# Set-up phase of a raw-Bass graph-attention kernel: order of the Vector and Scalar engines' reads of the transposed-input PSUM banks

A Trainium2 kernel in raw Bass, reviewed for correctness before it was run.

## The reference

~~~python
import numpy as np
import jax
import jax.numpy as jnp
def _softmax(x, axis=-1):
    return jax.nn.softmax(x, axis=axis)
def _gelu(x):
    return jax.nn.gelu(x, approximate=True)
def _silu(x):
    return jax.nn.silu(x)
def _sigmoid(x):
    return jax.nn.sigmoid(x)
def _layernorm(x, axis=-1, eps=1e-05):
    m = jnp.mean(x, axis=axis, keepdims=True)
    v = jnp.var(x, axis=axis, keepdims=True)
    return (x - m) / jnp.sqrt(v + eps)
def _scatter_add(tgt, idx, src, axis=0):
    return tgt.at[idx].add(src)
def _segment_sum(src, seg, n):
    return jax.ops.segment_sum(src, seg, n)
kernel_name = 'mk_adj_resnorm_d1_adj_r2_442dab'
def setup_inputs(seed: int=0):
    np.random.seed(seed)
    _w = jnp.asarray
    def _rec_inputs():
        import jax
        import jax.numpy as jnp
        _gk = jax.random.key(seed)
        x = -9.806e-05 + 1 * jax.random.normal(jax.random.fold_in(_gk, 1), (4096, 128), jnp.float32)
        _a = jax.random.bernoulli(jax.random.fold_in(_gk, 2), 0.000976562, (4096, 4096))
        _a = jnp.logical_or(_a, jnp.swapaxes(_a, -1, -2))
        _a = jnp.logical_or(_a, jnp.eye(4096, dtype=bool))
        adj = _a.astype(jnp.int32)
        return (x, adj)
    x, adj = _rec_inputs()
    def _L0_gnn_setup():
        import jax, jax.numpy as jnp
        import numpy as np
        NEG_INF = -9000000000000000.0
        LEAKY_SLOPE = 0.2
        key = jax.random.key(seed)
        k1, k2, k3, k4 = jax.random.split(key, 4)
        N, dim = (2048, 128)
        hidden = jax.random.normal(k1, (N, dim), dtype=jnp.float32)
        adj = jax.random.randint(k2, (N, N), 0, 5)
        W = jax.random.normal(k3, (4, dim), dtype=jnp.float32) * (1.0 / np.sqrt(dim))
        b = jax.random.normal(k4, (4,), dtype=jnp.float32) * 0.01
        return {'hidden': hidden, 'adj': adj, 'W': W, 'b': b}
    _L0_gnn_all = _L0_gnn_setup()
    _L0_gnn_in = {k: v for k, v in _L0_gnn_all.items() if k in ('W', 'b')}
    del _L0_gnn_all
    return {'x': x, 'adj': adj, 'L0_gnn_W': _L0_gnn_in['W'], 'L0_gnn_b': _L0_gnn_in['b']}
def reference(x, adj, L0_gnn_W, L0_gnn_b):
    import jax
    import jax.numpy as jnp
    def _L0_gnn_ref(hidden, adj, W, b):
        import jax, jax.numpy as jnp
        import numpy as np
        NEG_INF = -9000000000000000.0
        LEAKY_SLOPE = 0.2
        hw = hidden[None, :, :] * W[:, None, :]
        e = jnp.einsum('knd,md->knm', hw, hidden) + b[:, None, None]
        e = jax.nn.leaky_relu(e, negative_slope=LEAKY_SLOPE)
        neg = jnp.asarray(NEG_INF, dtype=e.dtype)
        alpha = jnp.where(adj == 1, e[0], neg)
        alpha = jnp.where(adj == 2, e[1], alpha)
        alpha = jnp.where(adj == 3, e[2], alpha)
        alpha = jnp.where(adj == 4, e[3], alpha)
        alpha = jax.nn.softmax(alpha, axis=-1)
        return alpha @ hidden
    x = _layernorm(x + _L0_gnn_ref(x, adj, L0_gnn_W, L0_gnn_b), axis=-1)
    return x
_drawn_inputs = setup_inputs
def setup_inputs(seed=0):
    import zlib
    import numpy as np
    out = dict(_drawn_inputs(seed))
    spreads = {}
    factors = {'L0_gnn_b': 50.318}
    for name, (base, spread) in spreads.items():
        noise = np.random.default_rng([zlib.crc32(name.encode()), seed]).standard_normal(out[name].shape)
        drawn = base * np.exp(spread * noise) if base else spread * noise
        out[name] = jnp.asarray(drawn.astype(out[name].dtype))
    for name, factor in factors.items():
        out[name] = (out[name] * factor).astype(out[name].dtype)
    return out
~~~

## The kernel before

This version failed with a data race:

~~~text
PsumBankConflict: PSUM bank conflict (core 0): DVE READ(work_ps) and the earlier Activation READ(work_ps) both use PSUM bank 4, partitions 0-31, and nothing orders them: the earlier instruction is Activation instruction #5 and engine DVE is only synchronized with Activation instructions through #4. Two engines may not access one 2048-byte PSUM bank within the same 32-partition quadrant at the same time, reads included and whether or not their bytes overlap (here partitions 0-127 on Activation and 0-127 on DVE): the bank is one single-ported RAM per partition and the hardware does not arbitrate. On trn2 the NEFF runs to completion and NRT reports TRAINIUM_NC_ERROR_TYPE_PSUM_COLLISION (NRT_EXEC_COMPLETED_WITH_ERR, code 1004), a colliding read can return corrupted data and a colliding Activation or DVE write is mostly dropped; measured for every pairing of a PE write, an Activation read or write and a DVE read or write in one block, clean across quadrants and across banks. Order the two with a semaphore wait, or put them on different banks. (neuron-cc's scheduler fences such pairs, in a pass concourse does not run; Tile serializes the accesses to each PSUM bank.)
Prior Instruction I-1815 : ACT Activation wait:S[bias_ready]>=2 out=[dt.float16@xwT_hi_set:[[4096, 128], [1, 128]]] in=[dt.float32@work_ps_set:[[2048, 128], [1, 128]], 0, dt.float32@w_scaled_set:[[1, 128], [1, 1]], 0] func=ActivationFunctionType.Copy  update:S[xwT_hi_begun]++1
[cut]
~~~

~~~python
import concourse.bass as bass
from concourse import mybir
from contextlib import ExitStack
P = 128
BANK = 512
SLOPE = 0.2
EPS = 1e-5
NEG = -9000000000000000.0
BIG = 2.0 ** 63
X_SCALE = 16.0
XW_SCALE = 64.0
PROB_SCALE = 4096.0
SCORE_SCALE = X_SCALE * XW_SCALE
PAD = 2.0 ** -20
TINY_SUM = 1e-30
FLAG_SCORE = 1e15
FLAG_PART = 32768.0
UNITS = 8
def graph_attention(nc, x_d, adj_d, w_d, b_d, out_d):
    f32, f16, bf16, i32 = mybir.dt.float32, mybir.dt.float16, mybir.dt.bfloat16, mybir.dt.int32
    ALU, ACT, AX = mybir.AluOpType, mybir.ActivationFunctionType, mybir.AxisListType
    N, D = x_d.shape
    HEADS = w_d.shape[0]
    TILES = N // P
    PAIRS = TILES // 2
    HALF = 2 * BANK
    QUARTERS = N // HALF
    BLOCKS = BANK // P
    assert D == P and N == UNITS * BANK and QUARTERS * 2 == UNITS
    x_rows = x_d.rearrange("(t p) d -> p t d", p=P)
    adj_tiles = adj_d.rearrange("(t p) m -> p t m", p=P)
    out_tiles = out_d.rearrange("(t p) d -> p t d", p=P)
    ctx = ExitStack()
    with ctx:
        def sb(name, shape, dt):
            return ctx.enter_context(nc.sbuf_tensor(name, shape, dt))
        def ps(name, shape, dt):
            return ctx.enter_context(nc.psum_tensor(name, shape, dt))
        def sem(name):
            return ctx.enter_context(nc.semaphore(name))
        x = sb("x", [P, TILES, D], f32)
        xparts = sb("xparts", [P, TILES, 2 * D], f16)
        xT_hi = sb("xT_hi", [P, N], f16)
        xT_lo = sb("xT_lo", [P, N], f16)
        xwT_hi = sb("xwT_hi", [P, N], f16)
        xwT_lo = sb("xwT_lo", [P, N], f16)
        adj = sb("adj", [P, 2, N], i32)
        mask = sb("mask", [P, 2, HALF], bf16)
        mask_last = sb("mask_last", [P, 2, HALF], bf16)
        relu = sb("relu", [P, 2, HALF], f32)
        probs = sb("probs", [P, 2, N], f32)
        probT_hi = sb("probT_hi", [P, 4, BANK], f16)
        probT_lo = sb("probT_lo", [P, 4, BANK], f16)
        ident = sb("ident", [P, P], f32)
        w_col = sb("w_col", [P, HEADS], f32)
        b_all = sb("b_all", [P, HEADS], f32)
        w_scaled = sb("w_scaled", [P, 1], f32)
        relu_bias = sb("relu_bias", [P, 1], f32)
        chunk_max = sb("chunk_max", [P, 2, QUARTERS], f32)
        row_max = sb("row_max", [P, TILES], f32)
        max_relu = sb("max_relu", [P, 2], f32)
        max_part = sb("max_part", [P, 2], f32)
        max_pad = sb("max_pad", [P, 2], f32)
        max_sum = sb("max_sum", [P, 2], f32)
        shift = sb("shift", [P, 2], f32)
        part_sum = sb("part_sum", [P, 2, QUARTERS], f32)
        scaled_sum = sb("scaled_sum", [P, 2, QUARTERS], f32)
        row_sum = sb("row_sum", [P, 2], f32)
        inv_sum = sb("inv_sum", [P, 2], f32)
        y_hi = sb("y_hi", [P, 2, D], f32)
        y = sb("y", [P, 2, D], f32)
        stats = sb("stats", [P, 2, 6], f32)
        mean_var = sb("mean_var", [P, 2, 2], f32)
        var_eps = sb("var_eps", [P, 2], f32)
        rstd = sb("rstd", [P, 2], f32)
        warm = sb("warm", [P, 1], f32)
        minus_half = sb("minus_half", [P, 1], f32)
        normed = sb("normed", [P, 2, D], f32)
        flag_parts = sb("flag_parts", [P, 2 * PAIRS + 1], f32)
        flag_scaled = sb("flag_scaled", [P, 2 * PAIRS + 1], f32)
        flag_row = sb("flag_row", [P, 1], f32)
        flag_max = sb("flag_max", [P, 1], f32)
        flag_word = sb("flag_word", [P, 1], i32)
        score_ps = ps("score_ps", [P, 2, HALF], f32)
        work_ps = ps("work_ps", [P, 4, BANK], f32)
        trans_ps = work_ps[:, 0:3, :]
        mixed_ps = work_ps[:, 3, :]
        x_loaded = [sem(f"x_loaded{c}") for c in range(QUARTERS)]
        w_loaded = sem("w_loaded")
        b_loaded = sem("b_loaded")
        cleared = sem("cleared")
        ident_ready = sem("ident_ready")
        xparts_hi = sem("xparts_hi")
        xparts_ready = sem("xparts_ready")
        xT_ready = sem("xT_ready")
        xT_hi_ready = sem("xT_hi_ready")
        xT_split = sem("xT_split")
        xwT_hi_begun = sem("xwT_hi_begun")
        xwT_begun = sem("xwT_begun")
        xwT_hi_ready = sem("xwT_hi_ready")
        xwT_split = sem("xwT_split")
        adj_begun = sem("adj_begun")
        bias_ready = sem("bias_ready")
        passed = sem("passed")
        adj_loaded = [sem(f"adj_loaded{s}") for s in range(2)]
        mask_ready = sem("mask_ready")
        mask_last_ready = sem("mask_last_ready")
        scores_ready = sem("scores_ready")
        masked_ready = sem("masked_ready")
        relu_ready = sem("relu_ready")
        leaky_ready = sem("leaky_ready")
        max_kept = sem("max_kept")
        max_part_ready = sem("max_part_ready")
        max_pad_ready = sem("max_pad_ready")
        max_relu_ready = sem("max_relu_ready")
        max_sum_ready = sem("max_sum_ready")
        shift_ready = sem("shift_ready")
        probs_ready = sem("probs_ready")
        transposed = sem("transposed")
        high_ready = sem("high_ready")
        low_ready = sem("low_ready")
        mixed = sem("mixed")
        sum_ready = sem("sum_ready")
        inv_ready = sem("inv_ready")
        y_hi_ready = sem("y_hi_ready")
        y_ready = sem("y_ready")
        stats_ready = sem("stats_ready")
        var_ready = sem("var_ready")
        eps_added = sem("eps_added")
        rstd_ready = sem("rstd_ready")
        norm_ready = sem("norm_ready")
        stored = [sem(f"stored{s}") for s in range(2)]
        flag_step = sem("flag_step")
        flag_local = sem("flag_local")
        flag_step_pool = sem("flag_step_pool")
        flag_ready = sem("flag_ready")
        g_transposed = sem("g_transposed")
        g_xT = sem("g_xT")
        g_adj = sem("g_adj")
        g_xw = sem("g_xw")
        g_scores = sem("g_scores")
        g_dve = sem("g_dve")
        g_alpha = sem("g_alpha")
        g_read = sem("g_read")
        g_probs = sem("g_probs")
        g_probT = sem("g_probT")
        g_copied = sem("g_copied")
        g_mixed = sem("g_mixed")
        g_var = sem("g_var")
        g_pool = sem("g_pool")
        g_norm = sem("g_norm")
        g_stored = sem("g_stored")
        block = ctx.enter_context(nc.Block())
        def back(r, lag):
            return (r - lag) // UNITS, (r - lag) % UNITS
        def exists(tile):
            return not isinstance(tile, int) or 0 <= tile < TILES
        def first(tile, n=1):
            return isinstance(tile, int) and tile < n
        def over_pairs(eng, pair, peeled, drained=2):
            for j in range(peeled):
                pair(j)
            with eng.Fori(peeled, PAIRS) as j:
                pair(j)
            for j in range(PAIRS, PAIRS + drained):
                pair(j)
        def set_up_ps(c):
            return work_ps[:, 2 * (c % 2):2 * (c % 2) + 2, :].rearrange("p a b -> p (a b)")
        def xw_columns(c):
            return slice(P if c == 0 else HALF * c, HALF * c + HALF)
        def in_set_up_ps(c):
            return set_up_ps(c)[:, P if c == 0 else 0:HALF]
        def settled(eng):
            eng.sem_inc(passed, 1)
        OWN_MASKS = QUARTERS - 1
        T_LAG = 12
        HI_LAG = T_LAG
        LO_LAG = T_LAG + 1
        MIX_LAG = T_LAG + 2
        EXP_LAG = 10
        @block.sync
        def _(sp):
            n = TILES // QUARTERS
            for c in range(QUARTERS):
                sp.dma_start(x[:, n * c:n * c + n, :], x_rows[:, n * c:n * c + n, :]).then_inc(x_loaded[c], 16)
                if c == 1:
                    sp.dma_start(adj[:, 0, 0:N // 2], adj_tiles[:, 0, 0:N // 2]).then_inc(adj_begun, 16)
            sp.dma_start(adj[:, 0, N // 2:N], adj_tiles[:, 0, N // 2:N]).then_inc(adj_loaded[0], 16)
            sp.dma_start(adj[:, 1, :], adj_tiles[:, 1, :]).then_inc(adj_loaded[1], 16)
            STORE_LAG = 5
            def pair(j):
                for s in range(2):
                    i = 2 * j + s
                    if exists(i) and not first(i, 2):
                        sp.wait_ge(mask_ready, OWN_MASKS * (i - 1))
                        sp.wait_ge(mask_last_ready, i - 1)
                        sp.dma_start(adj[:, s, :], adj_tiles[:, bass.ds(i, 1), :]).then_inc(adj_loaded[s], 16)
                    k = i - STORE_LAG
                    if exists(k):
                        store(k, 1 - s)
            def store(k, s):
                sp.wait_ge(norm_ready, k + 1)
                sp.dma_start(out_tiles[:, bass.ds(k, 1), :], normed[:, s, :]).then_inc(stored[s], 16)
            over_pairs(sp, pair, peeled=3, drained=3)
            for s in range(2):
                sp.wait_ge(stored[s], 16 * PAIRS)
            sp.wait_ge(flag_ready, 1)
            general = sp.value_load(flag_word[0:1, 0:1], min_val=0, max_val=1)
            with sp.If(general > 0):
                with sp.Fori(0, TILES) as t:
                    sp.dma_start(adj[:, 0, :], adj_tiles[:, bass.ds(t, 1), :]).then_inc(g_adj, 16)
                    sp.wait_ge(g_norm, t + 1)
                    sp.dma_start(out_tiles[:, bass.ds(t, 1), :], normed[:, 0, :]).then_inc(g_stored, 16)
                sp.wait_ge(g_stored, 16 * TILES)
            sp.nop()
        @block.gpsimd
        def _(pool):
            nc.gpsimd.memset(ident[:, :], 0.0).then_inc(cleared, 1)
            nc.gpsimd.memset(minus_half[:, :], -0.5).then_inc(cleared, 1)
            pool.wait_ge(cleared, 2)
            nc.gpsimd.affine_select(out=ident[:, :], in_=ident[:, :], compare_op=ALU.not_equal, fill=1.0, base=0,
                                    pattern=[[-1, P]], channel_multiplier=1).then_inc(ident_ready, 1)
            def make_mask(i, s):
                pool.wait_ge(adj_loaded[s], 8 * (i - s) + 16)
                if not first(i, 2):
                    pool.wait_ge(masked_ready, QUARTERS * i - QUARTERS)
                settled(pool)
                nc.gpsimd.tensor_scalar(mask_last[:, s, :], adj[:, s, N - HALF:N], -1.0, BIG,
                                        ALU.add, ALU.mult).then_inc(mask_last_ready, 1)
            def leaky(i, s, c):
                q = QUARTERS * i + c
                part = probs[:, s, HALF * c:HALF * c + HALF]
                pool.wait_ge(relu_ready, q + 1)
                nc.gpsimd.tensor_tensor(part, part, relu[:, c % 2, :], ALU.add).then_inc(leaky_ready, 1)
            def layer_norm(i, s):
                pool.wait_ge(var_ready, i + 1)
                settled(pool)
                nc.gpsimd.tensor_scalar(var_eps[:, s:s + 1], mean_var[:, s, 1:2], EPS, None,
                                        ALU.add).then_inc(eps_added, 1)
                pool.wait_ge(eps_added, i + 1)
                nc.gpsimd.tensor_tensor(rstd[:, s:s + 1], var_eps[:, s:s + 1], minus_half[:, :],
                                        ALU.pow).then_inc(rstd_ready, 1)
                pool.wait_ge(rstd_ready, i + 1)
                if not first(i, 2):
                    pool.wait_ge(stored[s], 8 * (i - s))
                settled(pool)
                nc.gpsimd.tensor_scalar(normed[:, s, :], y[:, s, :], mean_var[:, s, 0:1], rstd[:, s:s + 1],
                                        ALU.subtract, ALU.mult).then_inc(norm_ready, 1)
            make_mask(0, 0)
            def pair(j):
                for s in range(2):
                    i = 2 * j + s
                    for c in range(QUARTERS):
                        if exists(i):
                            leaky(i, s, c)
                        if exists(i) and c == QUARTERS - 1:
                            nc.gpsimd.tensor_copy(row_max[:, bass.ds(i, 1)],
                                                  chunk_max[:, s, QUARTERS - 1:QUARTERS]).then_inc(max_kept, 1)
                        if c == 1 and exists(i - 3):
                            layer_norm(i - 3, 1 - s)
                        if c == 1 and exists(i + 1):
                            make_mask(i + 1, 1 - s)
            for j in range(3):
                pair(j)
            with pool.Fori(3, PAIRS - 1) as j:
                pair(j)
            for j in range(PAIRS - 1, PAIRS + 1):
                pair(j)
            pool.wait_ge(flag_local, 1)
            nc.gpsimd.partition_all_reduce(flag_max[:, :], flag_row[:, :], P,
                                           bass.bass_isa.ReduceOp.max).then_inc(flag_step_pool, 1)
            pool.wait_ge(flag_step_pool, 1)
            nc.gpsimd.tensor_scalar(flag_word[:, :], flag_max[:, :], 1.0, None, ALU.is_gt).then_inc(flag_ready, 1)
            layer_norm(TILES - 1, 1)
            pool.wait_ge(flag_ready, 1)
            general = pool.value_load(flag_word[0:1, 0:1], min_val=0, max_val=1)
            with pool.If(general > 0):
                for s in range(2):
                    pool.wait_ge(stored[s], 16 * PAIRS)
                with pool.Fori(0, TILES) as t:
                    pool.wait_ge(g_var, t + 1)
                    settled(pool)
                    nc.gpsimd.tensor_scalar(var_eps[:, 0:1], mean_var[:, 0, 1:2], EPS, None,
                                            ALU.add).then_inc(g_pool, 1)
                    pool.wait_ge(g_pool, 2 * t + 1)
                    nc.gpsimd.tensor_tensor(rstd[:, 0:1], var_eps[:, 0:1], minus_half[:, :],
                                            ALU.pow).then_inc(g_pool, 1)
                    pool.wait_ge(g_pool, 2 * t + 2)
                    settled(pool)
                    nc.gpsimd.tensor_scalar(normed[:, 0, :], y[:, 0, :], mean_var[:, 0, 0:1], rstd[:, 0:1],
                                            ALU.subtract, ALU.mult).then_inc(g_norm, 1)
                    pool.wait_ge(g_stored, 16 * t + 16)
            pool.nop()
        @block.tensor
        def _(pe):
            def make_xT(c):
                pe.wait_ge(x_loaded[c], 16)
                if c >= 2:
                    pe.wait_ge(xT_split, c - 1)
                    pe.wait_ge(xwT_split, c - 1)
                for k in range(HALF // P):
                    last = nc.tensor.transpose(set_up_ps(c)[:, P * k:P * k + P], x[:, HALF // P * c + k, :],
                                               ident[:, :])
                last.then_inc(xT_ready, 1)
            pe.wait_ge(ident_ready, 1)
            make_xT(0)
            make_xT(1)
            def scores(j, r):
                off, u = back(r, 0)
                i = 2 * j + off
                if not exists(i):
                    return
                c, h = u // 2, u % 2
                if first(i) and h == 0:
                    pe.wait_ge(xT_split, c + 1)
                if u == 0 and first(i):
                    pe.wait_ge(xwT_begun, 1)
                elif u == 0 and first(i, 2):
                    pe.wait_ge(xwT_split, 1)
                if h == 0 and not (isinstance(i, int) and QUARTERS * i + c < 2):
                    pe.wait_ge(masked_ready, QUARTERS * i + c - 1)
                out = score_ps[:, c % 2, h * BANK:h * BANK + BANK]
                cols = slice(u * BANK, u * BANK + BANK)
                rows = bass.ds(P * i, P)
                nc.tensor.matmul(out, xwT_hi[:, rows], xT_hi[:, cols], start=True, stop=False)
                nc.tensor.matmul(out, xwT_hi[:, rows], xT_lo[:, cols], start=False, stop=False)
                nc.tensor.matmul(out, xwT_lo[:, rows], xT_hi[:, cols], start=False, stop=True)\
                    .then_inc(scores_ready, 1)
            def transposes(j, r):
                off, g = back(r, T_LAG)
                i = 2 * j + off
                if not exists(i):
                    return
                if g == 0 and first(i):
                    pe.wait_ge(xT_split, QUARTERS)
                    pe.wait_ge(xwT_split, QUARTERS)
                if g % 2 == 0:
                    pe.wait_ge(probs_ready, QUARTERS * i + g // 2 + 1)
                if g >= 3 or not first(i):
                    pe.wait_ge(low_ready, UNITS * i + g - (2 if g >= 3 else 4 if g == 2 else 1))
                for k in range(BLOCKS):
                    m = g * BANK + k * P
                    last = nc.tensor.transpose(trans_ps[:, g % 3, P * k:P * k + P], probs[:, off % 2, m:m + P],
                                               ident[:, :])
                last.then_inc(transposed, 1)
            def mix(j, r):
                off, g = back(r, MIX_LAG)
                i = 2 * j + off
                if not exists(i) or g == 0:
                    return
                if g == 1:
                    if first(i):
                        pe.wait_ge(xparts_ready, QUARTERS)
                    else:
                        pe.wait_ge(y_ready, i)
                    mix_unit(i, 0)
                mix_unit(i, g)
            def mix_unit(i, g):
                pe.wait_ge(low_ready, UNITS * i + g + 1)
                for k in range(BLOCKS):
                    m = g * BLOCKS + k
                    hi = probT_hi[:, g % 4, P * k:P * k + P]
                    lo = probT_lo[:, g % 4, P * k:P * k + P]
                    nc.tensor.matmul(mixed_ps[:, 0:2 * D], hi, xparts[:, m, :], start=(m == 0), stop=False,
                                     skip_group_check=True)
                    last = nc.tensor.matmul(mixed_ps[:, 0:D], lo, xparts[:, m, 0:D], start=False,
                                            stop=(m == TILES - 1), skip_group_check=True)
                last.then_inc(mixed, 1)
            def pair(j):
                for r in range(2 * UNITS):
                    scores(j, r)
                    if isinstance(j, int) and j == 0 and r in (3, 5):
                        make_xT(r // 2 + 1)
                    transposes(j, r)
                    mix(j, r)
            over_pairs(pe, pair, peeled=2)
            pe.wait_ge(flag_ready, 1)
            general = pe.value_load(flag_word[0:1, 0:1], min_val=0, max_val=1)
            with pe.If(general > 0):
                for c in range(QUARTERS):
                    if c >= 2:
                        pe.wait_ge(g_xT, c - 1)
                    for k in range(HALF // P):
                        last = nc.tensor.transpose(score_ps[:, c % 2, P * k:P * k + P],
                                                   x[:, HALF // P * c + k, :], ident[:, :])
                    last.then_inc(g_transposed, 1)
                pe.wait_ge(g_xT, QUARTERS)
                with pe.Fori(0, TILES) as t:
                    pe.wait_ge(g_xw, t + 1)
                    for n in range(HEADS * UNITS):
                        u, k = n // HEADS, n % HEADS
                        if n >= 2:
                            pe.wait_ge(g_read, HEADS * UNITS * t + n - 1)
                        nc.tensor.matmul(score_ps[:, n % 2, 0:BANK], relu[:, 0, P * k:P * k + P],
                                         probs[:, 1, u * BANK:u * BANK + BANK], start=True, stop=True)\
                            .then_inc(g_scores, 1)
                    pe.wait_ge(g_probs, t + 1)
                    for g in range(UNITS):
                        for k in range(BLOCKS):
                            m = g * BANK + k * P
                            last = nc.tensor.transpose(trans_ps[:, 0, P * k:P * k + P], probs[:, 0, m:m + P],
                                                       ident[:, :])
                        last.then_inc(g_probT, 1)
                        pe.wait_ge(g_copied, UNITS * t + g + 1)
                        for k in range(BLOCKS):
                            m = g * BLOCKS + k
                            last = nc.tensor.matmul(mixed_ps[:, 0:D], relu[:, 1, P * k:P * k + P],
                                                    x[:, m, :], start=(m == 0), stop=(m == TILES - 1))
                        last.then_inc(g_mixed, 1)
            pe.nop()
        @block.scalar
        def _(act):
            act.dma_start(w_col[:, :], w_d.rearrange("k d -> d k"), allow_slow_non_contiguous=True).then_inc(w_loaded, 16)
            act.dma_start(b_all[:, :], b_d.rearrange("(a k) -> a k", a=1).broadcast_to([P, HEADS]))\
                .then_inc(b_loaded, 16)
            act.wait_ge(cleared, 2)
            nc.scalar.activation(warm[:, :], minus_half[:, :], ACT.Exp)
            def xT_high(c):
                act.wait_ge(xT_ready, c + 1)
                nc.scalar.activation(xT_hi[:, HALF * c:HALF * c + HALF], set_up_ps(c), ACT.Copy,
                                     scale=X_SCALE).then_inc(xT_hi_ready, 1)
            def xwT_high(c):
                if c == 0:
                    act.wait_ge(xwT_begun, 1)
                else:
                    act.wait_ge(xT_split, c + 1)
                nc.scalar.activation(xwT_hi[:, xw_columns(c)], in_set_up_ps(c), ACT.Copy,
                                     scale=w_scaled[:, :]).then_inc(xwT_hi_ready, 1)
            def x_high(c):
                rows = slice(TILES // QUARTERS * c, TILES // QUARTERS * (c + 1))
                act.wait_ge(x_loaded[c], 16)
                nc.scalar.activation(xparts[:, rows, 0:D], x[:, rows, :], ACT.Copy, scale=X_SCALE)\
                    .then_inc(xparts_hi, 1)
            xT_high(0)
            act.wait_ge(bias_ready, 2)
            nc.scalar.activation(xwT_hi[:, 0:P], set_up_ps(0)[:, 0:P], ACT.Copy, scale=w_scaled[:, :])\
                .then_inc(xwT_hi_begun, 1)
            xT_high(1)
            xwT_high(0)
            x_high(0)
            x_high(1)
            xwT_high(1)
            def do_relu(j, r):
                off, u = back(r, 3)
                i = 2 * j + off
                if u % 2 or not exists(i):
                    return
                q = QUARTERS * i + u // 2
                c = u // 2
                act.wait_ge(masked_ready, q + 1)
                if not (isinstance(q, int) and q < 2):
                    act.wait_ge(leaky_ready, q - 1)
                nc.scalar.activation(relu[:, c % 2, :], probs[:, off % 2, HALF * c:HALF * c + HALF], ACT.Relu,
                                     bias=relu_bias[:, :], scale=1.0 / SLOPE - 1.0).then_inc(relu_ready, 1)
            def do_exp(j, r):
                off, u = back(r, EXP_LAG)
                i = 2 * j + off
                if u % 2 or not exists(i):
                    return
                s, c = off % 2, u // 2
                if c == 0:
                    act.wait_ge(shift_ready, i + 1)
                    if not first(i, 2):
                        act.wait_ge(sum_ready, i - 1)
                act.wait_ge(leaky_ready, QUARTERS * i + c + 1)
                part = probs[:, s, HALF * c:HALF * c + HALF]
                nc.scalar.activation(part, part, ACT.Exp, bias=shift[:, s:s + 1], scale=SLOPE / SCORE_SCALE,
                                     accum_out=part_sum[:, s, c:c + 1]).then_inc(probs_ready, 1)
            def do_high(j, r):
                off, g = back(r, HI_LAG)
                i = 2 * j + off
                if not exists(i):
                    return
                act.wait_ge(transposed, UNITS * i + g + 1)
                if not (isinstance(i, int) and UNITS * i + g < 4):
                    act.wait_ge(mixed, UNITS * i + g - 3)
                nc.scalar.activation(probT_hi[:, g % 4, :], trans_ps[:, g % 3, :], ACT.Copy,
                                     scale=PROB_SCALE).then_inc(high_ready, 1)
            def pair(j):
                for r in range(2 * UNITS):
                    do_high(j, r)
                    do_relu(j, r)
                    do_exp(j, r)
                    if isinstance(j, int) and j == 0 and r in (5, 7):
                        xwT_high(r // 2)
                    if isinstance(j, int) and j == 0 and r in (3, 5):
                        xT_high(r // 2 + 1)
                        x_high(r // 2 + 1)
            over_pairs(act, pair, peeled=2)
            act.wait_ge(flag_ready, 1)
            general = act.value_load(flag_word[0:1, 0:1], min_val=0, max_val=1)
            with act.If(general > 0):
                for c in range(QUARTERS):
                    act.wait_ge(g_transposed, c + 1)
                    nc.scalar.activation(probs[:, 1, HALF * c:HALF * c + HALF], score_ps[:, c % 2, :],
                                         ACT.Copy).then_inc(g_xT, 1)
                with act.Fori(0, TILES) as t:
                    act.wait_ge(g_alpha, t + 1)
                    nc.scalar.activation(probs[:, 0, :], probs[:, 0, :], ACT.Exp, bias=shift[:, 0:1],
                                         accum_out=part_sum[:, 0, 0:1]).then_inc(g_probs, 1)
                    for g in range(UNITS):
                        act.wait_ge(g_probT, UNITS * t + g + 1)
                        if g:
                            act.wait_ge(g_mixed, UNITS * t + g)
                        nc.scalar.activation(relu[:, 1, 0:BANK], trans_ps[:, 0, :], ACT.Copy).then_inc(g_copied, 1)
            act.nop()
        @block.vector
        def _(dve):
            dve.wait_ge(w_loaded, 16)
            nc.vector.tensor_scalar(w_scaled[:, :], w_col[:, 0:1], XW_SCALE, None, ALU.mult).then_inc(bias_ready, 1)
            dve.wait_ge(b_loaded, 16)
            nc.vector.tensor_scalar(relu_bias[:, :], b_all[:, 0:1], (1.0 / SLOPE - 1.0) * SCORE_SCALE, None,
                                    ALU.mult).then_inc(bias_ready, 1)
            dve.wait_ge(bias_ready, 2)
            def split_xT(c):
                cols = slice(HALF * c, HALF * c + HALF)
                dve.wait_ge(xT_hi_ready, c + 1)
                nc.vector.scalar_tensor_tensor(out=xT_lo[:, cols], in0=set_up_ps(c), scalar=X_SCALE,
                                               in1=xT_hi[:, cols], op0=ALU.mult, op1=ALU.subtract)\
                    .then_inc(xT_split, 1)
            def split_xwT(c):
                dve.wait_ge(xwT_hi_ready, c + 1)
                nc.vector.scalar_tensor_tensor(out=xwT_lo[:, xw_columns(c)], in0=in_set_up_ps(c),
                                               scalar=w_scaled[:, :], in1=xwT_hi[:, xw_columns(c)],
                                               op0=ALU.mult, op1=ALU.subtract).then_inc(xwT_split, 1)
            split_xT(0)
            dve.wait_ge(xwT_hi_begun, 1)
            nc.vector.scalar_tensor_tensor(out=xwT_lo[:, 0:P], in0=set_up_ps(0)[:, 0:P], scalar=w_scaled[:, :],
                                           in1=xwT_hi[:, 0:P], op0=ALU.mult, op1=ALU.subtract)\
                .then_inc(xwT_begun, 1)
            def do_set_up(r):
                if r == 1:
                    split_xT(1)
                elif r == 3:
                    split_xwT(0)
                elif r == 4:
                    split_xwT(1)
                    split_xT(2)
                elif r == 6:
                    split_xT(3)
                    split_xwT(2)
                elif r == 8:
                    split_xwT(3)
            def do_x_low(c):
                rows = slice(TILES // QUARTERS * c, TILES // QUARTERS * (c + 1))
                dve.wait_ge(xparts_hi, c + 1)
                nc.vector.scalar_tensor_tensor(out=xparts[:, rows, D:2 * D], in0=x[:, rows, :], scalar=X_SCALE,
                                               in1=xparts[:, rows, 0:D], op0=ALU.mult, op1=ALU.subtract)\
                    .then_inc(xparts_ready, 1)
            def do_low(j, r):
                off, g = back(r, LO_LAG)
                i = 2 * j + off
                if not exists(i):
                    return
                dve.wait_ge(high_ready, UNITS * i + g + 1)
                if not (isinstance(i, int) and UNITS * i + g < 4):
                    dve.wait_ge(mixed, UNITS * i + g - 3)
                nc.vector.scalar_tensor_tensor(out=probT_lo[:, g % 4, :], in0=trans_ps[:, g % 3, :], scalar=PROB_SCALE,
                                               in1=probT_hi[:, g % 4, :], op0=ALU.mult, op1=ALU.subtract)\
                    .then_inc(low_ready, 1)
            def do_mask(j, r):
                off, u = back(r, 1)
                i = 2 * j + off
                if u % 2 or not exists(i):
                    return
                c, s = u // 2, off % 2
                if c == OWN_MASKS:
                    return
                if first(i) and c == 0:
                    dve.wait_ge(adj_begun, 16)
                elif first(i) and c == 2 or not first(i) and c == 0:
                    dve.wait_ge(adj_loaded[s], 8 * (i - s) + 16)
                if not first(i) or c == 2:
                    dve.wait_ge(masked_ready, QUARTERS * i + (-1, -2, 1)[c])
                nc.vector.tensor_scalar(mask[:, c % 2, :], adj[:, s, HALF * c:HALF * c + HALF], -1.0, BIG,
                                        ALU.add, ALU.mult).then_inc(mask_ready, 1)
            def do_masked(j, r):
                off, u = back(r, 2)
                i = 2 * j + off
                if u % 2 or not exists(i):
                    return
                c, s = u // 2, off % 2
                q = QUARTERS * i + c
                if c < OWN_MASKS:
                    dve.wait_ge(mask_ready, OWN_MASKS * i + c + 1)
                else:
                    dve.wait_ge(mask_last_ready, i + 1)
                if not first(i, 2):
                    dve.wait_ge(transposed, UNITS * i - 2 * UNITS + 2 * c + 2)
                dve.wait_ge(scores_ready, 2 * q + 2)
                if c:
                    dve.wait_ge(masked_ready, q)
                elif not first(i, 2):
                    dve.wait_ge(max_kept, i - 1)
                settled(dve)
                nc.vector.tensor_tensor_reduce(
                    out=probs[:, s, HALF * c:HALF * c + HALF], in0=score_ps[:, c % 2, :],
                    in1=mask[:, c % 2, :] if c < OWN_MASKS else mask_last[:, s, :],
                    scale=1.0, scalar=chunk_max[:, s, c - 1:c] if c else -3e38, op0=ALU.add, op1=ALU.max,
                    accum_out=chunk_max[:, s, c:c + 1]).then_inc(masked_ready, 1)
            def do_max(j, r, step):
                off, u = back(r, (8, 9, 9)[step])
                i = 2 * j + off
                if u or not exists(i):
                    return
                s = off % 2
                m = chunk_max[:, s, QUARTERS - 1:QUARTERS]
                if step == 0:
                    dve.wait_ge(masked_ready, QUARTERS * i + QUARTERS)
                    nc.vector.tensor_scalar(max_part[:, s:s + 1], m, PAD / SCORE_SCALE, None,
                                            ALU.mult).then_inc(max_part_ready, 1)
                    nc.vector.tensor_scalar(max_relu[:, s:s + 1], m, 1.0 / SLOPE - 1.0, relu_bias[:, :],
                                            ALU.mult, ALU.add).then_inc(max_relu_ready, 1)
                    dve.wait_ge(max_part_ready, i + 1)
                    nc.vector.scalar_tensor_tensor(out=max_pad[:, s:s + 1], in0=m, scalar=-PAD / SCORE_SCALE,
                                                   in1=max_part[:, s:s + 1], op0=ALU.mult, op1=ALU.max)\
                        .then_inc(max_pad_ready, 1)
                elif step == 1:
                    dve.wait_ge(max_relu_ready, i + 1)
                    nc.vector.scalar_tensor_tensor(out=max_sum[:, s:s + 1], in0=max_relu[:, s:s + 1], scalar=0.0,
                                                   in1=m, op0=ALU.max, op1=ALU.add).then_inc(max_sum_ready, 1)
                else:
                    dve.wait_ge(max_sum_ready, i + 1)
                    dve.wait_ge(max_pad_ready, i + 1)
                    nc.vector.scalar_tensor_tensor(out=shift[:, s:s + 1], in0=max_sum[:, s:s + 1],
                                                   scalar=-SLOPE / SCORE_SCALE, in1=max_pad[:, s:s + 1],
                                                   op0=ALU.mult, op1=ALU.subtract).then_inc(shift_ready, 1)
            def do_tail(j, r, step):
                off, u = back(r, (18, 19, 22, 22, 23, 24)[step])
                i = 2 * j + off
                if u or not exists(i):
                    return
                s = off % 2
                if step == 0:
                    dve.wait_ge(probs_ready, QUARTERS * i + QUARTERS)
                    nc.vector.tensor_scalar(scaled_sum[:, s, :], part_sum[:, s, :], X_SCALE * PROB_SCALE, TINY_SUM,
                                            ALU.mult, ALU.add, accum_out=row_sum[:, s:s + 1]).then_inc(sum_ready, 1)
                elif step == 1:
                    dve.wait_ge(sum_ready, i + 1)
                    nc.vector.reciprocal(inv_sum[:, s:s + 1], row_sum[:, s:s + 1]).then_inc(inv_ready, 1)
                elif step == 2:
                    dve.wait_ge(inv_ready, i + 1)
                    dve.wait_ge(mixed, UNITS * i + UNITS)
                    nc.vector.scalar_tensor_tensor(out=y_hi[:, s, :], in0=mixed_ps[:, 0:D],
                                                   scalar=inv_sum[:, s:s + 1],
                                                   in1=x[:, bass.ds(i, 1), :].rearrange("p a d -> p (a d)"),
                                                   op0=ALU.mult, op1=ALU.add).then_inc(y_hi_ready, 1)
                elif step == 3:
                    dve.wait_ge(y_hi_ready, i + 1)
                    if not first(i, 2):
                        dve.wait_ge(norm_ready, i - 1)
                    nc.vector.scalar_tensor_tensor(out=y[:, s, :], in0=mixed_ps[:, D:2 * D],
                                                   scalar=inv_sum[:, s:s + 1], in1=y_hi[:, s, :],
                                                   op0=ALU.mult, op1=ALU.add).then_inc(y_ready, 1)
                elif step == 4:
                    dve.wait_ge(y_ready, i + 1)
                    nc.vector.bn_stats(stats[:, s, :], y[:, s, :]).then_inc(stats_ready, 1)
                else:
                    dve.wait_ge(stats_ready, i + 1)
                    settled(dve)
                    nc.vector.bn_aggr(mean_var[:, s, :], stats[:, s, :]).then_inc(var_ready, 1)
            def do_range_flag(j, n):
                share = N // PAIRS
                part = (xT_hi, xwT_hi)[n][:, bass.ds(share * j, share)]
                nc.vector.tensor_reduce(flag_parts[:, bass.ds(2 * j + n, 1)], part, AX.X, ALU.max,
                                        apply_absolute_value=True).then_inc(flag_step, 1)
            def do_flags():
                n = 2 * PAIRS
                dve.wait_ge(max_kept, TILES)
                nc.vector.tensor_reduce(flag_parts[:, n:n + 1], row_max[:, :], AX.X, ALU.max,
                                        apply_absolute_value=True).then_inc(flag_step, 1)
                dve.wait_ge(flag_step, n + 1)
                nc.vector.tensor_scalar(flag_scaled[:, 0:n], flag_parts[:, 0:n], 1.0 / FLAG_PART, None,
                                        ALU.mult).then_inc(flag_step, 1)
                nc.vector.tensor_scalar(flag_scaled[:, n:n + 1], flag_parts[:, n:n + 1], 1.0 / FLAG_SCORE, None,
                                        ALU.mult).then_inc(flag_step, 1)
                dve.wait_ge(flag_step, n + 3)
                nc.vector.tensor_reduce(flag_row[:, :], flag_scaled[:, :], AX.X, ALU.max).then_inc(flag_local, 1)
            def pair(j):
                for r in range(2 * UNITS):
                    do_tail(j, r, 2)
                    do_low(j, r)
                    do_tail(j, r, 3)
                    do_tail(j, r, 4)
                    do_tail(j, r, 5)
                    do_max(j, r, 1)
                    do_mask(j, r)
                    do_masked(j, r)
                    do_max(j, r, 2)
                    do_tail(j, r, 0)
                    do_tail(j, r, 1)
                    if isinstance(j, int) and j == 0:
                        do_set_up(r)
                    if isinstance(j, int) and j == 0 and r in (9, 10, 11, 12):
                        do_x_low(r - 9)
                    if not (isinstance(j, int) and j >= PAIRS) and r in (13, 15):
                        do_range_flag(j, (r - 13) // 2)
                    if isinstance(j, int) and j == PAIRS and r == 3:
                        do_flags()
                    do_max(j, r, 0)
            over_pairs(dve, pair, peeled=2)
            dve.wait_ge(flag_ready, 1)
            general = dve.value_load(flag_word[0:1, 0:1], min_val=0, max_val=1)
            with dve.If(general > 0):
                dve.wait_ge(norm_ready, TILES)
                STEPS = HEADS + UNITS * (3 + 3 * HEADS) + 4
                with dve.Fori(0, TILES) as t:
                    done = 0
                    def own(instruction):
                        nonlocal done
                        done += 1
                        instruction.then_inc(g_dve, 1)
                        dve.wait_ge(g_dve, STEPS * t + done)
                    dve.wait_ge(g_xT, QUARTERS)
                    dve.wait_ge(g_adj, 16 * t + 16)
                    for k in range(HEADS):
                        own(nc.vector.tensor_scalar(relu[:, 0, P * k:P * k + P],
                                                    probs[:, 1, bass.ds(P * t, P)],
                                                    w_col[:, k:k + 1], None, ALU.mult))
                    nc.vector.tensor_copy(row_sum[:, 1:2], row_sum[:, 0:1]).then_inc(g_xw, 1)
                    for u in range(UNITS):
                        cols = slice(u * BANK, u * BANK + BANK)
                        alpha, a = probs[:, 0, cols], adj[:, 0, cols]
                        tmp = [adj[:, 1, n * BANK:n * BANK + BANK].bitcast(f32) for n in range(3)]
                        own(nc.vector.tensor_scalar(tmp[0], a, 1.0, NEG, ALU.is_lt, ALU.mult))
                        own(nc.vector.tensor_scalar(tmp[1], a, float(HEADS), NEG, ALU.is_gt, ALU.mult))
                        own(nc.vector.tensor_tensor(alpha, tmp[0], tmp[1], ALU.add))
                        for k in range(HEADS):
                            n = HEADS * u + k
                            dve.wait_ge(g_scores, HEADS * UNITS * t + n + 1)
                            nc.vector.tensor_scalar(tmp[0], score_ps[:, n % 2, 0:BANK], b_all[:, k:k + 1], None,
                                                    ALU.add).then_inc(g_read, 1)
                            dve.wait_ge(g_read, HEADS * UNITS * t + n + 1)
                            own(nc.vector.scalar_tensor_tensor(out=tmp[1], in0=tmp[0], scalar=SLOPE, in1=tmp[0],
                                                               op0=ALU.mult, op1=ALU.max))
                            own(nc.vector.scalar_tensor_tensor(out=tmp[2], in0=a, scalar=float(k + 1), in1=tmp[1],
                                                               op0=ALU.is_equal, op1=ALU.mult))
                            own(nc.vector.tensor_tensor(alpha, alpha, tmp[2], ALU.add))
                    own(nc.vector.tensor_reduce(chunk_max[:, 0, 0:1], probs[:, 0, :], AX.X, ALU.max))
                    nc.vector.tensor_scalar(shift[:, 0:1], chunk_max[:, 0, 0:1], -1.0, None,
                                            ALU.mult).then_inc(g_alpha, 1)
                    dve.wait_ge(g_probs, t + 1)
                    own(nc.vector.reciprocal(inv_sum[:, 0:1], part_sum[:, 0, 0:1]))
                    dve.wait_ge(g_mixed, UNITS * t + UNITS)
                    own(nc.vector.scalar_tensor_tensor(out=y[:, 0, :], in0=mixed_ps[:, 0:D],
                                                       scalar=inv_sum[:, 0:1],
                                                       in1=x[:, bass.ds(t, 1), :].rearrange("p a d -> p (a d)"),
                                                       op0=ALU.mult, op1=ALU.add))
                    own(nc.vector.bn_stats(stats[:, 0, :], y[:, 0, :]))
                    settled(dve)
                    nc.vector.bn_aggr(mean_var[:, 0, :], stats[:, 0, :]).then_inc(g_var, 1)
                    dve.wait_ge(g_norm, t + 1)
                    STEPS_USED = done
                assert STEPS_USED == HEADS + UNITS * (3 + 3 * HEADS) + 4, STEPS_USED
            dve.nop()
_INS = ["x", "adj", "L0_gnn_W", "L0_gnn_b"]
def kernel(**inputs):
    import numpy as np
    import concourse.bacc as bacc
    from concourse import mybir as mb
    from concourse.bass_utils import run_bass_kernel_spmd
    nc = bacc.Bacc("TRN2", target_bir_lowering=False, num_devices=1)
    arrays, args = {}, []
    for name in _INS:
        a = np.ascontiguousarray(inputs[name])
        arrays[f"in_{name}"] = a
        args.append(nc.dram_tensor(f"in_{name}", a.shape, mb.dt.from_np(a.dtype), kind="ExternalInput").ap())
    out = nc.dram_tensor("out", inputs["x"].shape, mb.dt.float32, kind="ExternalOutput").ap()
    graph_attention(nc, *args, out)
    return run_bass_kernel_spmd(nc, [arrays], core_ids=[0]).results[0]["out"]
~~~

## The change

The kernel computes one masked graph-attention layer with residual and layer norm, pipelined over 32 row tiles with hand-placed semaphores on five engines. During set-up, TensorE transposes `x` into `work_ps`; ScalarE takes fp16 high parts of the scaled and weighted copies, and VectorE takes the low-part residues. The first 128 columns of the weighted copy are made early so that tile 0's scores can start. The change makes VectorE wait for ScalarE's early read of those banks before its own first read, so that the two engines take turns on PSUM banks 4 and 5.

~~~diff
--- before.py
+++ after.py
@@ -522,10 +522,10 @@
                 dve.wait_ge(xwT_hi_ready, c + 1)
                 nc.vector.scalar_tensor_tensor(out=xwT_lo[:, xw_columns(c)], in0=in_set_up_ps(c),
                                                scalar=w_scaled[:, :], in1=xwT_hi[:, xw_columns(c)],
                                                op0=ALU.mult, op1=ALU.subtract).then_inc(xwT_split, 1)
+            dve.wait_ge(xwT_hi_begun, 1)
             split_xT(0)
-            dve.wait_ge(xwT_hi_begun, 1)
             nc.vector.scalar_tensor_tensor(out=xwT_lo[:, 0:P], in0=set_up_ps(0)[:, 0:P], scalar=w_scaled[:, :],
                                            in1=xwT_hi[:, 0:P], op0=ALU.mult, op1=ALU.subtract)\
                 .then_inc(xwT_begun, 1)
             def do_set_up(r):
~~~

## The check

The check is the build for the chip, then a run in the instruction-level simulator with its race detector on. The run must end, and the outputs must be finite and agree with the reference within bounds. The ways it can end:

A. it passes
B. a data race: two accesses to the same memory (SBUF, PSUM or DRAM) that nothing orders, a PSUM bank conflict among them
C. a semaphore race: a wait that different increments can meet, or an increment or clear that is not ordered with a wait and can change what the wait sees
D. deadlock or hang: instructions wait on each other for ever, whether the build finds the cycle, the simulator stops, or the run times out
E. NaN or inf turns up in an output or on the way
F. wrong values: finite, but they differ from the reference by more than the check allows
G. a read of memory that was never written or still holds another tile's data, or an access out of bounds
H. the build refuses the kernel: no space, an operand or instruction that the hardware rules do not allow, or a check of the builder such as low-precision accumulation
I. the chip stops the program with an error

## The review, before the run

**Reported conflict, banks 4 and 5.** `score_ps` fills banks 0-3 and `work_ps` banks 4-7, so `set_up_ps(0)` is banks 4-5 and `set_up_ps(1)` is banks 6-7. ScalarE reads banks 4-5 in `xT_high(0)`, then in the `xwT_hi[:, 0:P]` copy that raises `xwT_hi_begun`. VectorE now executes `dve.wait_ge(xwT_hi_begun, 1)` before `split_xT(0)`, so both ScalarE reads precede it. The PSUM page of the Trainium skill counts read against read as a collision, so this order is needed.

**ScalarE's next read of the pair.** `xT_high(1)` is on banks 6-7. `xwT_high(0)` returns to 4-5 behind `act.wait_ge(xwT_begun, 1)`. VectorE raises that on the instruction after `split_xT(0)`, so both VectorE reads precede it. `split_xwT(0)` waits for `xwT_hi_ready >= 1`.

**New cycle?** ScalarE's early copy needs `bias_ready >= 2` and `xT_ready >= 1`. VectorE raises the first before the moved wait, and PE raises the second with no VectorE input. No cycle.

**Other set-up chunks.**
- c=1: `split_xT(1)` waits `xT_hi_ready >= 2`, `xwT_high(1)` waits `xT_split >= 2`, `split_xwT(1)` waits `xwT_hi_ready >= 2`.
- c=2 and c=3 alternate the same way with counts 3 and 4.
- `make_xT(2)` and `make_xT(3)` wait for `xT_split` and `xwT_split` at 1 and 2, which cover every reader of the reused pair.
- Issue order matches the counts: `split_xwT` at r = 3, 4, 6, 8; `xwT_high(2)` and `xwT_high(3)` at r = 5, 7.

**Hand-over to the steady state.** The first `transposes` waits for both split counts at 4, so banks 4-7 are free.

**`trans_ps`, three banks.** The previous user of the bank is three units back inside a tile. Across tiles g=0, 1, 2 follow g=6, 7, 5. The needed `low_ready` counts are 8i+g-2, 8i-1, 8i and 8i-2, exactly what the code waits for. `do_low` waits for `high_ready`, so ScalarE and VectorE take turns.

**`mixed_ps`.** VectorE reads after `mixed >= 8i+8`; PE restarts after `y_ready >= i`.

**`score_ps`.** Chunk q reuses the banks of q-2 after `masked_ready >= q-1`.

**SBUF reuse.**
- `probT_hi` and `probT_lo` are four deep behind `mixed >= v-3`.
- `relu` is two deep behind `leaky_ready >= q-1`.
- `probs` is rewritten per chunk behind `transposed`.
- `mask` uses offsets -1, -2 and +1, which match its three users.
- `adj` is reloaded after `mask_ready >= 3(i-1)` and `mask_last_ready >= i-1`.
- Tile 0's split `adj` load is covered by `adj_begun` for chunks 0-1 and `adj_loaded[0]` for chunks 2-3.

**Deadlock.** With global step R=16j+r, every PE, ScalarE and VectorE wait points to an earlier step, or to the same step in the order PE then ScalarE. Pool's `layer_norm(i-3)` needs VectorE step 8i; Pool reaches it after about 8i+5. The drain covers VectorE's last step, 272 of 287. DMA thresholds are multiples of 16, and each store semaphore has one transfer in flight.

**Early tile 0.** Its rows are `xwT[:, 0:P]`, covered by `xwT_begun`. Tile 1 waits for `xwT_split >= 1`; tiles from 8 on follow the wait for 4.

**Numerics.** The score is 1024·e. The relu term is 4·1024·relu(e+b), and scaling by 0.2/1024 drops only the constant 0.2·b, which softmax ignores. Masked entries near -2^63 give exp 0. The self-loop keeps every row sum positive. The fallback flag stays 0.

**Least trusted place.** The chain of alternating ScalarE and VectorE reads on `work_ps` in the first eight steps deserves the least trust: the earlier run stopped at its start, so that run says nothing about the rest. Each link found above has its wait.

A 0.86, B 0.05, C 0.02, D 0.02, E 0.01, F 0.02, G 0.01, H 0.01, I 0.00
Forecast: A.

## The result

The version passed the check.

## Why

**What decides it.** The two versions differ only in the place of `dve.wait_ge(xwT_hi_begun, 1)`. With the wait after `split_xT(0)`, the run stopped with a `PsumBankConflict` on bank 4. With the wait before it, the check passed.

**The reported pair.** The printed prior instruction writes 128 columns of `xwT_hi`, reads `work_ps` and updates `xwT_hi_begun`. Only ScalarE's early copy does that. The VectorE instruction is cut from the message, but the code names it. `split_xT(0)` reads `set_up_ps(0)`, banks 4-5, and the only wait on ScalarE ahead of it was `dve.wait_ge(xT_hi_ready, c + 1)`. That wait covers `xT_high(0)` but not the early copy after it. The residue read was already behind `xwT_hi_begun`. Both sides only read. The PSUM page of the Trainium skill counts a ScalarE read and a VectorE read of one bank and quadrant as a collision.

**The return trip.** ScalarE comes back to banks 4-5 in `xwT_high(0)`, behind `act.wait_ge(xwT_begun, 1)`. VectorE raises that on the residue instruction, which follows `split_xT(0)`, so one wait covers both VectorE reads. Had the increment stood on `split_xT(0)`, ScalarE could have read while the residue read was still open. Not run.

**No cycle from the earlier wait.** ScalarE's early copy needs `bias_ready >= 2` and `xT_ready >= 1`. VectorE makes both `bias_ready` increments ahead of the moved wait, and `make_xT(0)` waits only for `x_loaded[0]` and `ident_ready`, neither of which needs VectorE; nor does `cleared >= 2`, which ScalarE waits for at its start.

Two slips would have closed a cycle; neither was run.
- With the wait ahead of the `relu_bias` instruction, VectorE would stand before the second `bias_ready` increment while ScalarE stood before the early copy. Each would wait for the other.
- A wait for `xT_split` added before ScalarE's early copy would do the same. ScalarE would stand before the copy that raises `xwT_hi_begun`, and VectorE before `split_xT(0)`, which raises `xT_split`.

**The rest of set-up.** `make_xT(2)` and `make_xT(3)` overwrite a bank pair after `pe.wait_ge(xT_split, c - 1)` and `pe.wait_ge(xwT_split, c - 1)`. The second counts the last reader of the pair. At `make_xT(2)`, a wait on `xT_split` alone would leave the reads of `xwT_high(0)` and `split_xwT(0)` open. Not run. At `make_xT(3)`, PE has already waited for `xT_split >= 3` in the scores of r = 4, and VectorE issues `split_xwT(1)` ahead of `split_xT(2)`, which raises that count.

**Steady state.** The three `trans_ps` banks serve eight units per tile, so units 0, 1 and 2 reuse the banks of the previous tile's units 6, 7 and 5. The needed `low_ready` counts are 8i-1, 8i and 8i-2, which `(2 if g >= 3 else 4 if g == 2 else 1)` gives. Using the value 2 throughout would ask for 8i-2 and 8i-1 at units 0 and 1, one too few each. Not run. `mixed_ps` restarts only after `pe.wait_ge(y_ready, i)`, and `y` is its last reader.

**What the evidence does not settle.** The failed run stopped at its first conflict, so it says nothing of later code. The passing run covers only the code it executed. By the magnitudes of these inputs the flag should stay 0, which would leave the `general > 0` branches unexecuted, but no output shows the flag. The cost in time of the later start of `split_xT(0)` is not shown either.

## On a chip

No chip run is shown. By the PSUM page and the tool message, unordered reads of one bank and quadrant by two engines, if they overlap in time, can end on trn2 with status 1004 and corrupted data; the pass shows such pairs ordered only in the code that was executed. The ScalarE page gives `exp` a measured error of up to 165 ULP on trn2 for inputs in [1,2), and nothing shown says whether the simulator has that error.

## The review in hindsight

The forecast was right. The deciding step was to list every reader of banks 4-5 in issue order on both engines. The review then checked that the moved wait covers both ScalarE reads and that `xwT_begun` covers both VectorE reads. The cycle test, asking who raises `bias_ready` and `xT_ready`, closed the one new risk of the move.

One statement is too broad: "every PE, ScalarE and VectorE wait points to an earlier step, or to the same step in the order PE then ScalarE". Between engines, and counting waits on a numbered step, set-up has four exceptions.
- ScalarE's `xwT_high(1)`, ahead of its loop, waits for `xT_split >= 2`, which VectorE raises at r = 1.
- PE's `make_xT(2)` at r = 3 waits for `xwT_split >= 1`, which VectorE raises in the same step, so there VectorE comes before PE.
- PE's tile-0 scores at r = 4 and r = 6 wait for `xT_split` at 3 and 4, which VectorE raises in those same steps.

None closes a cycle. `split_xT(1)` needs `xT_high(1)`, and `split_xwT(0)` needs `xwT_high(0)`; ScalarE issues both ahead of `xwT_high(1)`. VectorE's `do_masked` at r = 2 needs from PE only the scores of r = 0 and 1. `split_xT(2)` and `split_xT(3)` need `make_xT(2)` and `make_xT(3)`, which PE issues at r = 3 and 5, and `do_masked` at r = 4 and 6 needs only scores that PE issues by r = 3 and 5. The conclusion stood, but these places called for their own check.

## What to carry to other kernels

When two engines read one PSUM bank and quadrant, order the reads as if one were a write: the tool message and the PSUM page both count read against read as a conflict. Check that a wait covers the other engine's last access to the bank, not merely the instruction that produced the operand. When a wait is moved earlier, list what its signaller needs, directly or through other engines, and check that whatever of it comes from the waiting engine is issued before the new place.
